# A change to a kernel

A Trainium2 kernel in raw Bass. Each change is traced through the code before it is run; then its result is given, and at the end why.

## The inputs

From the reference program:

~~~python
kernel_name = 'mk_conv_preact_d2_conv_nhwc128_r4_1607e8'
~~~

The reference program's inputs, by name, type and shape:

~~~text
x: float32 [1, 96, 96, 32]
L0_conv_mask: float32 [1, 96, 96]
L0_conv_ln_gamma: float32 [32]
L0_conv_ln_beta: float32 [32]
L0_conv_w_bias: float32 [4, 32]
L0_conv_wq: float32 [4, 32, 32]
L0_conv_wk: float32 [4, 32, 32]
L0_conv_wv: float32 [4, 32, 32]
L0_conv_wg: float32 [4, 32, 32]
L0_conv_bg: float32 [4, 32]
L0_conv_wo: float32 [32, 128]
L0_conv_bo: float32 [32]
L1_conv_mask: float32 [1, 96, 96]
L1_conv_ln_in_w: float32 [32]
L1_conv_ln_in_b: float32 [32]
L1_conv_a_g_w: float32 [32, 32]
L1_conv_a_g_b: float32 [32]
L1_conv_a_p_w: float32 [32, 32]
L1_conv_a_p_b: float32 [32]
L1_conv_b_g_w: float32 [32, 32]
L1_conv_b_g_b: float32 [32]
L1_conv_b_p_w: float32 [32, 32]
L1_conv_b_p_b: float32 [32]
L1_conv_g_w: float32 [32, 32]
L1_conv_g_b: float32 [32]
L1_conv_ln_out_w: float32 [32]
L1_conv_ln_out_b: float32 [32]
L1_conv_z_w: float32 [32, 32]
L1_conv_z_b: float32 [32]
~~~

## The kernel

This version passes the check below. Parts that the changes do not touch are left out, as marked.

~~~python
from contextlib import ExitStack
import concourse.bass as bass
from concourse import mybir
N = 96
C = 32
H = 4
HD = H * C
COPIES = 4
P = 128
TOKENS = N * N
GROUP = 4
BLOCKS = N // GROUP
GN = GROUP * N
CHUNKS = 4
CB = BLOCKS // CHUNKS
BODY = 8
SLOTS = 4
GATES = 3
VALUES = 2
PW = (GATES + VALUES) * C
BANK = 512
QUADS = BLOCKS // 4
TRI_BANKS = C // GROUP
FIRST_STACK = 4
STORES = 3
EPS = 1e-5
INF = 1e9
def triangle_kernel(nc, x, mask0, gamma0, beta0, w_bias, wq, wk, wv, wg, bg, wo, bo,
# ... lines 29 to 32 left out
    ALU = mybir.AluOpType
    ACT = mybir.ActivationFunctionType
    AX = mybir.AxisListType
    ctx = ExitStack()
    with ctx:
        def sb(name, shape, dt=f32):
            return ctx.enter_context(nc.sbuf_tensor(name, shape, dt))
        def sem(name):
            return ctx.enter_context(nc.semaphore(name))
# ... lines 42 to 46 left out
        gate_sb = sb("gate_sb", [N, BLOCKS, GROUP, C])
        x_stack = sb("x_stack", [P, GROUP, BLOCKS, N], f32r)
# ... lines 49 to 67 left out
        bo_row = sb("bo_row", [N, C])
        norm_in = sb("norm_in", [6, C])
        norm_wide = sb("norm_wide", [6, C, GROUP])
        gb = sb("gb", [P, 6])
        rows_in = sb("rows_in", [2, PW + C])
        mask_in = sb("mask_in", [N, N])
        mask1_in = sb("mask1_in", [N, N])
        mask_v = sb("mask_v", [N, N])
        mask_parts = sb("mask_parts", [N, 2, H, N])
        mask1_t = sb("mask1_t", [N, N])
        w_all = sb("w_all", [P, 3 * HD + H + 6 + C])
        w_hi = sb("w_hi", [P, 3 * HD], f32r)
        wa_st = sb("wa_st", [P, HD], f32r)
        wv_st = sb("wv_st", [P, HD], f32r)
        wg_st = sb("wg_st", [P, HD], f32r)
        table = sb("table", [1, 5])
        tri_st = sb("tri_st", [P, PW], f32r)
        members = sb("members", [P, GROUP])
        wb_diag = sb("wb_diag", [P, H, GROUP])
        w_wide = sb("w_wide", [H, C, GROUP])
        wo_t = sb("wo_t", [HD, C])
        tri_g = sb("tri_g", [P, GROUP, GATES * C])
        tri_v = sb("tri_v", [P, GROUP, VALUES * C])
        tri_z = sb("tri_z", [P, GROUP, C])
        tri_b = sb("tri_b", [P, PW + C], f32r)
        rows_hi = sb("rows_hi", [2, PW + C], f32r)
        lo_row = sb("lo_row", [2, 1])
        ones_r = sb("ones_r", [P, N], f32r)
        stat = sb("stat", [P, QUADS + 6])
        tok = sb("tok", [N, 4, BLOCKS, GROUP])
        u_split = sb("u_split", [P, 2, 2, GN], f32r)
        xs = sb("xs", [P, 2, GROUP, N], f32r)
        u_st = sb("u_st", [P, 2, H, GROUP, N], f32r)
        pair_bias = sb("pair_bias", [N, H, N])
        bias_hi = sb("bias_hi", [P, H, N], f32r)
        bias_lo = sb("bias_lo", [P, 2, GROUP, H, N], f32r)
        neg_max = sb("neg_max", [N, BODY, H])
        den = sb("den", [N, BODY, H])
        rden = sb("rden", [N, BODY, H])
        probs = sb("probs", [N, SLOTS, H, N])
        probs_t = sb("probs_t", [P, 2, H, N])
        v_sb = sb("v_sb", [P, 2, GROUP, HD])
        g_sb = sb("g_sb", [HD, 2, GROUP, N])
        o_sb = sb("o_sb", [HD, 2, GROUP, N])
# ... lines 112 to 115 left out
        SHARED = max(3 * BLOCKS * N, 2 * C * N + BLOCKS * N)
# ... lines 117 to 121 left out
        x_parts = shared[:, BLOCKS * N:3 * BLOCKS * N].rearrange("p (t b j) -> p t b j", t=2, j=N)
        ab = shared[0:N, 0:2 * C * N].rearrange("k (t h i) -> k t h i", t=2, h=C)
        zn_t = shared[:, 2 * C * N:2 * C * N + BLOCKS * N].rearrange("p (b j) -> p b j", j=N)
        tn_t = zn_t
        blocks_t = square.rearrange("j b f c -> j (b f c)").rearrange("j (b c f) -> j b c f", c=C, f=GROUP)
        squared_d = work.rearrange("j b f c -> j (b f c)").rearrange("j (b c f) -> j b c f", c=C, f=GROUP)
        def by_blocks(v):
            return v.rearrange("j b f c -> j (b f c)").rearrange("j (b c f) -> j b c f", c=C, f=GROUP)
        tri_t, tri_centered, tri_squares = by_blocks(xt), by_blocks(work), by_blocks(square)
        tri_sums = o_sb[0:N].rearrange("j s f n -> j (s f n)")[:, 0:TRI_BANKS * N].rearrange(
            "j (n t) -> j n t", n=TRI_BANKS)
        free = g_sb.rearrange("p s f n -> p (s f n)")
        z_const = free[0:N, 0:HD]
        z_centering = free[:, HD:2 * HD]
        z_scaled = free[:, 2 * HD:3 * HD]
        z_centered = free[:, 3 * HD:4 * HD]
        beta_wide = free[:, 4 * HD:4 * HD + N]
        gate_const = v_sb[0:N].rearrange("j s i c -> j s (i c)").rearrange("j s (b f c) -> j s b f c", f=GROUP, c=C)
        mask_flat = maps[0:2 * GROUP].rearrange("p t b f c -> p (t b f c)").rearrange(
            "p (b n) -> p b n", b=BLOCKS)
        gates_ab, masked = (probs.rearrange("j s h k -> j (s h k)")[:, t * 3 * HD * VALUES:(t + 1) * 3 * HD * VALUES]
                            .rearrange("j (s f c) -> j s f c", s=3, f=GROUP) for t in range(2))
        bias_t = gate_sb[0:GROUP * H].rearrange("p b f c -> p (b f c)")[:, 0:BLOCKS * N].rearrange(
            "p (b j) -> p b j", j=N)
        banks = [ctx.enter_context(nc.psum_tensor(f"bank{n}", [P, BANK], f32)) for n in range(8)]
        bank_ug = banks[0]
        bank_v = banks[1]
        bank_w = banks[7]
        bank_stat = banks[6]
        bank_t = banks[2]
        bank_o = banks[3]
        bank_s = banks[4:8]
        x_loaded = [sem(f"x_loaded{f}") for f in range(GROUP)]
        weights_loaded = sem("weights_loaded")
        weights2_loaded = sem("weights2_loaded")
        ident_zeroed = sem("ident_zeroed")
        ident_made = sem("ident_made")
        zeroed = sem("zeroed")
        consts_made = sem("consts_made")
        dve_chain = sem("dve_chain")
        wq_scaled = sem("wq_scaled")
        widened = sem("widened")
        scales_ready = sem("scales_ready")
        prep_mm = sem("prep_mm")
        prep_copied = sem("prep_copied")
        prep2_mm = sem("prep2_mm")
        prep2_copied = sem("prep2_copied")
        rows_split = sem("rows_split")
        mask_split = sem("mask_split")
        mask_spread = sem("mask_spread")
# ... lines 172 to 185 left out
        normed = sem("normed")
# ... lines 187 to 193 left out
        gates_masked = sem("gates_masked")
# ... lines 195 to 232 left out
        proj_done = sem("proj_done")
        gates_ready = sem("gates_ready")
        ab_ready = sem("ab_ready")
# ... lines 236 to 241 left out
        def row(v):
            return v.rearrange("(o c) -> o c", o=1)
        def need(eng, s, value):
            if not isinstance(value, int) or value > 0:
                eng.wait_ge(s, value)
# ... lines 247 to 249 left out
        S_AHEAD, T_BEHIND, PV_BEHIND = 2, 3, 4
        U_AHEAD = 3
        Y_AFTER = 2 * GROUP + 1
        STEPS = N - GROUP + Y_AFTER + 2
        def live(r, m):
            return 0 <= BODY * r + m < N if isinstance(r, int) else True
        def group(r, m):
            return r * (BODY // GROUP) + m // GROUP
        def par(m):
            return (m // GROUP) % 2
        def uses(r, m):
            return r + m // BODY + 1
        def run_steps(eng, step):
            for m in range(BODY):
                step(0, m)
            with eng.Fori(1, N // BODY - 2) as r:
                for m in range(BODY):
                    step(r, m)
            for s in range(N - 2 * BODY, STEPS):
                step(s // BODY, s % BODY)
        BIAS_AFTER = 3
        RAW_EARLY = 4
        def raw_bank(q, layer):
            return (q + 4 * layer) % 8
        ZN_AHEAD = 3
        Z_AFTER = 2
        W_ALL = 3 * HD + H + 6 + C
        CONSTS = 4
        STAGED = 6
        ZEROED = 4
        WEIGHT_DMAS = 16 * (9 + len(norm_rows))
        WEIGHT2_DMAS = 16 * (3 + len(tri_weights) + len(tri_biases))
        def gate_bank(b):
            return banks[(4, 0, 1)[b % 3]]
        def value_bank(b):
            return banks[(2, 3, 5)[b % 3]]
        def z_bank(q):
            return banks[4 + q] if q < 4 else banks[q - 2]
        def scale_gates(eng, q):
            at = slice(4 * q, 4 * q + 4)
            return eng.tensor_tensor(gate_sb[:, at], gate_sb[:, at],
                                     tok[:, 3, at].unsqueeze(3).to_broadcast([N, 4, GROUP, C]), ALU.mult)
        block = ctx.enter_context(nc.Block())
        @block.sync
        def _(sp):
            for f in range(GROUP):
                sp.dma_start(xt[:, :, f, :],
                             x[0, f * BLOCKS:(f + 1) * BLOCKS].rearrange("b j c -> j b c")).then_inc(x_loaded[f], 16)
            for n, v in enumerate(norm_rows):
                sp.dma_start(norm_in[n:n + 1, :], row(v)).then_inc(weights_loaded, 16)
            sp.dma_start(mask1_in[:, :], mask1[0]).then_inc(weights2_loaded, 16)
            sp.dma_start(tri_in2[:, :], b_p_w).then_inc(weights2_loaded, 16)
            sp.dma_start(wz_in[:, :], z_w).then_inc(weights2_loaded, 16)
            for n, w in enumerate(tri_weights):
                sp.dma_start(tri_in[n * C:(n + 1) * C, :], w).then_inc(weights2_loaded, 16)
            for n, v in enumerate(tri_biases):
                sp.dma_start(rows_in[:, n * C:(n + 1) * C], row(v).to_broadcast([2, C])).then_inc(weights2_loaded, 16)
            def stack(at, blocks, done):
                for k in range(COPIES):
                    sp.dma_start(x_stack[k * C:(k + 1) * C, :, bass.ds(at, blocks), :].bitcast(f32).rearrange("c f b j -> c f (b j)"),
                                 x_parts[:, k % 2, bass.ds(at, blocks), :].rearrange("p b j -> p (b j)")).then_inc(done, 16)
            sp.wait_ge(parts_ready, FIRST_STACK // 4)
# ... lines 312 to 322 left out
            def stage(g, p):
                sp.dma_start(xs[:, p].bitcast(f32),
                             x_stack[:, :, bass.ds(g, 1), :].rearrange("p f b j -> p f (b j)").bitcast(f32)
                             ).then_inc(staged[p], 16)
                sp.dma_start(bias_lo[N:N + 2, p].bitcast(f32).rearrange("t f h k -> t f (h k)"),
                             mask_flat[:, bass.ds(g, 1), :]).then_inc(staged[p], 16)
                for t, split_done in enumerate((u_hi, u_lo)):
                    sp.wait_ge(split_done, g + 1)
                    for k in (2 * t, 2 * t + 1):
                        sp.dma_start(
                            u_st[k * C:(k + 1) * C, p].bitcast(f32).rearrange("c h f k -> c h (f k)"),
                            u_split[:, p, t].bitcast(f32)).then_inc(staged[p], 16)
            def step_sp(r, m):
                if m % GROUP or not live(r, m + GROUP):
                    return
                g = group(r, m) + 1
                need(sp, scores_done, GROUP * (g - 1))
                stage(g, par(m + GROUP))
                if m == 0 and live(r, BODY + GROUP * (FIRST_STACK - 2)):
                    need(sp, stacked_more, 16 * COPIES * r)
                    stack(2 * r + FIRST_STACK, 2, stacked_more)
# ... lines 344 to 362 left out
        def _(pool):
# ... lines 364 to 374 left out
            over_heads = mask_v[:, None, :].to_broadcast([N, H, N])
            pool.tensor_scalar(mask_v[:, :], mask_in[:, :], -1.0, INF, ALU.add, ALU.mult).then_inc(mask_split, 1)
            pool.wait_ge(mask_split, 1)
            pool.tensor_copy(mask_parts[:, 0].bitcast(f32r), over_heads).then_inc(mask_split, 1)
# ... lines 379 to 387 left out
            def normalise(r, m):
                if not live(r, m):
                    return
                pool.wait_ge(rden_ready, BODY * r + m + 1)
                pool.tensor_tensor(probs[:, m % SLOTS], probs[:, m % SLOTS],
                                   rden[:, m, :].unsqueeze(2).to_broadcast([N, H, N]),
                                   ALU.mult).then_inc(probs_ready, 1)
            run_steps(pool, normalise)
            for q in range(1, QUADS):
# ... lines 397 to 400 left out
            for q in range(QUADS):
                at = slice(4 * q, 4 * q + 4)
                pool.wait_ge(gates_ready, 2 * (4 * q + 4))
                constant = z_const.rearrange("j (f c) -> j f c", f=GROUP)[:, None, :, :].to_broadcast([N, 4, GROUP, C])
                pool.tensor_tensor(gate_const[:, q % 2], gate_sb[:, at], constant, ALU.mult).then_inc(const_gated, 1)
                pool.wait_ge(const_gated, 2 * q + 1)
                pool.tensor_tensor(res[:, at], res[:, at], gate_const[:, q % 2], ALU.add).then_inc(const_gated, 1)
# ... lines 408 to 412 left out
        def _(act):
# ... lines 414 to 420 left out
            act.dma_start(bg_col[:, :], bg.rearrange("h (d o) -> (h d) o", o=1)).then_inc(weights_loaded, 16)
            act.dma_start(bo_row[:, :], row(bo).to_broadcast([N, C])).then_inc(weights_loaded, 16)
            def raw_copy(q, layer):
                act.wait_ge(raw_transposed, QUADS * layer + q + 1)
                act.activation(raw_t[:, 4 * q:4 * q + 4].rearrange("p b j -> p (b j)"),
                               banks[raw_bank(q, layer)][:, 0:GN], ACT.Copy,
                               accum_out=stat[:, q:q + 1]).then_inc(raw_copied, 1)
            def load_table(n, function):
                act.activation(table[:, n:n + 1], ident[0:1, 0:1], function)
            def norm_front(layer):
# ... lines 431 to 442 left out
                for q in range(QUADS):
                    act.wait_ge(d_done, QUADS * layer + q + 1)
                    act.activation(squared_d[:, 4 * q:4 * q + 4].rearrange("j b c f -> j (b c f)"),
                                   banks[q][0:N, :], ACT.Square).then_inc(d_squared, 1)
                    if not layer and q < GROUP:
                        second_diagonals(q)
                if layer:
                    act.wait_ge(z_prep_mm, 1)
                    act.activation(z_centered, bank_w[:, 0:HD], ACT.Copy)
                    act.activation(z_const, bank_w[0:N, HD:2 * HD], ACT.Copy).then_inc(z_prep_copied, 1)
                act.wait_ge(var_ready, 2 * layer + 2)
                act.activation(tok[:, 2], tok[:, 1], ACT.Sqrt).then_inc(root_ready, 1)
            def first_weights():
                act.wait_ge(weights_loaded, WEIGHT_DMAS)
                act.activation(wq_in[:, :, :], wq_in[:, :, :], ACT.Copy, scale=float(C) ** -0.5).then_inc(wq_scaled, 1)
                act.activation(w_wide[0:H], wb_in[:, :].unsqueeze(2).to_broadcast([H, C, GROUP]), ACT.Copy)
                act.activation(norm_wide[:, :, :], norm_in[:, :].unsqueeze(2).to_broadcast([6, C, GROUP]),
                               ACT.Copy).then_inc(widened, 1)
            def first_copies():
                act.wait_ge(prep_mm, 1)
                act.activation(w_all[:, :], bank_w[:, 0:W_ALL], ACT.Copy).then_inc(prep_copied, 1)
                act.wait_ge(weights2_loaded, WEIGHT2_DMAS)
                for n, w in enumerate((tri_in[:, :], tri_in2[:, :], wz_in[:, :])):
                    rows = w.shape[0]
                    act.activation(w_wide2[0:rows, n], w.unsqueeze(2).to_broadcast([rows, C, GROUP]),
                                   ACT.Copy).then_inc(widened, 1)
            def second_diagonals(f):
                of = members[:, f:f + 1]
                act.wait_ge(prep2_mm, 1)
                act.activation(tri_g[:, f, :], bank_w[:, 0:GATES * C], ACT.Copy, scale=of)
                act.activation(tri_v[:, f, :], bank_w[:, GATES * C:PW], ACT.Copy, scale=of)
                act.activation(tri_z[:, f, :], bank_w[:, PW:PW + C], ACT.Copy, scale=of)
                if f == GROUP - 1:
                    act.activation(mask1_t[:, :], bank_w[0:N, PW + C:PW + C + N], ACT.Copy).then_inc(prep2_copied, 1)
            act.wait_ge(ident_made, 1)
            load_table(0, ACT.Sqrt)
            norm_front(0)
            load_table(1, ACT.Exp)
            act.wait_ge(tri_stack_mm, 1)
            act.wait_ge(stacks_made, 3)
            act.activation(w_all[:, 0:PW], bank_w[:, 0:PW], ACT.Copy).then_inc(tri_stack_copied, 1)
            act.wait_ge(consts_made, CONSTS)
            act.wait_ge(prep_copied, 1)
            for f in range(GROUP):
                act.activation(wb_diag[:, :, f], w_all[:, 3 * HD:3 * HD + H], ACT.Copy, scale=members[:, f:f + 1])
            act.activation(gb[:, :], w_all[:, 3 * HD + H:3 * HD + H + 6], ACT.Copy).then_inc(scales_ready, 1)
            act.wait_ge(scales_ready, 1)
            for b in range(QUADS + BIAS_AFTER):
                if b < QUADS:
                    act.wait_ge(transposed, b + 1)
                    act.activation(x_t[:, 4 * b:4 * b + 4, :].rearrange("p b j -> p (b j)"), banks[6 + b % 2][:, 0:GN],
                                   ACT.Identity, scale=gb[:, 0:1], bias=gb[:, 1:2]).then_inc(x_t_ready, 1)
                if b >= BIAS_AFTER:
                    q = b - BIAS_AFTER
                    act.wait_ge(bias_mm, q + 1)
                    act.activation(bias_t[:, 4 * q:4 * q + 4, :].rearrange("p b j -> p (b j)"),
                                   banks[q][0:GROUP * H, 0:GN], ACT.Copy).then_inc(bias_copied, 1)
            def high_part(g, p):
                act.wait_ge(u_done, g + 1)
                act.activation(u_split[:, p, 0], bank_ug[:, 0:GN], ACT.Copy).then_inc(u_hi, 1)
            def step_act(r, m):
                if not live(r, m):
# ... lines 505 to 519 left out
            def gate_of(g, p):
                act.wait_ge(g_done, g + 1)
                act.activation(g_sb[:, p].rearrange("p i q -> p (i q)"), bank_ug[:, 0:GN], ACT.Tanh,
                               scale=0.5, bias=bg_half[:, 0:1]).then_inc(g_ready, 1)
            high_part(0, 0)
            act.activation(bg_half[:, :], bg_col[:, :], ACT.Copy, scale=0.5)
            act.activation(wo_t[:, :], w_all[:, 3 * HD + H + 6:W_ALL], ACT.Copy, scale=0.5)
            high_part(1, 1)
            act.wait_ge(bias_ready, 1)
            act.activation(bias_lo[0:N, 1], bias_lo[0:N, 0, 0:1].bitcast(f32).to_broadcast([N, GROUP, H, N]),
                           ACT.Copy).then_inc(bias_copy, 1)
            act.wait_ge(staged[0], 16 * STAGED)
            high_part(2, 0)
            run_steps(act, step_act)
            load_table(2, ACT.Sqrt)
            norm_front(1)
            load_table(3, ACT.Sigmoid)
            def zn_copy(q):
                act.wait_ge(transposed, QUADS + q + 1)
                act.activation(zn_t[:, 4 * q:4 * q + 4, :].rearrange("p b j -> p (b j)"), banks[6 + q % 2][:, 0:GN],
                               ACT.Identity, scale=gb[:, 2:3], bias=gb[:, 3:4]).then_inc(zn_ready, 1)
                if q:
                    act.wait_ge(zn_ready, q + 1)
                    act.activation(zn_hi[:, q - 1], zn_t[:, 4 * q:4 * q + 4, :].rearrange("p b j -> p (b j)"),
                                   ACT.Copy).then_inc(zn_hi_ready, 1)
            for q in range(ZN_AHEAD):
                zn_copy(q)
            for b in range(BLOCKS):
                if 0 < b <= QUADS - ZN_AHEAD:
                    zn_copy(ZN_AHEAD + b - 1)
                act.wait_ge(proj_done, 2 * b + 1)
                need(act, gates_masked, b - 2)
                gates = gate_bank(b)[0:N, 0:GATES * HD].rearrange("p (f c) -> p f c", f=GROUP)
                act.activation(gates_ab[:, b % 3], gates[:, :, 0:2 * C], ACT.Sigmoid).then_inc(gates_ready, 1)
                act.activation(gate_sb[:, b], gates[:, :, 2 * C:3 * C], ACT.Sigmoid).then_inc(gates_ready, 1)
            for b in range(TRI_BANKS):
                act.wait_ge(tri_done, b + 1)
                act.activation(tri_t[:, :, b * GROUP:(b + 1) * GROUP, :].rearrange("p b h f -> p h f b"),
                               banks[4 + b % 4][0:N, 0:GN].rearrange("p (h f b) -> p h f b", h=GROUP, f=GROUP),
                               ACT.Copy).then_inc(tri_copied, 1)
            for q in range(QUADS):
                act.wait_ge(block_t, q + 1)
                act.activation(tn_t[:, 4 * q:4 * q + 4, :].rearrange("p b j -> p (b j)"), banks[q % 4][:, 0:GN],
                               ACT.Copy).then_inc(tn_ready, 1)
                n = q - 1
                if 0 <= n < CHUNKS:
                    act.wait_ge(centered, n + 1)
                    act.activation(tri_squares[:, n * CB:(n + 1) * CB], tri_centered[:, n * CB:(n + 1) * CB],
                                   ACT.Square).then_inc(squared, 1)
            act.wait_ge(var_ready, 5)
            act.activation(tok[:, 2], tok[:, 1], ACT.Sqrt).then_inc(root_ready, 1)
        @block.vector
        def _(dve):
            chain = [0]
            def link(ins):
                chain[0] += 1
                ins.then_inc(dve_chain, 1)
                dve.wait_ge(dve_chain, chain[0])
            def split(dst, hi, src, lows):
                return dve.scalar_tensor_tensor(dst, hi.bitcast(f32), lows, src, ALU.mult, ALU.add)
            for k in range(COPIES):
                dve.memset(lo_w[k * C:(k + 1) * C, :], -1.0 if k >= COPIES // 2 else 0.0)
            link(dve.memset(ones_r[:, :].bitcast(f32), 0.0))
            link(dve.memset(tri_b[:, :].bitcast(f32), 0.0))
            link(dve.memset(ones_r[0:2, :].bitcast(f32), 1.0))
            dve.wait_ge(ident_made, 1)
            link(dve.tensor_copy(ident_r[:, :], ident[:, 0:N]))
# ... lines 587 to 591 left out
            dve.tensor_scalar(averaging[:, :, :], per_channel[:, None, :].to_broadcast([P, GROUP, C]), 1.0 / TOKENS,
                              None, ALU.mult).then_inc(consts_made, 1)
            dve.tensor_tensor(centering[:, :, :], ident[:, :].rearrange("p (f c) -> p c f", f=GROUP),
                              per_member[:, None, :].to_broadcast([P, C, GROUP]), ALU.subtract).then_inc(consts_made, 1)
            dve.tensor_scalar(lo_row[:, :], ident[0:2, 1:2], -1.0, None, ALU.mult)
            link(dve.memset(ident_r[N:P, :].bitcast(f32), 0.0))
            dve.memset(ident_r[N:N + 2, :].bitcast(f32), 1.0).then_inc(consts_made, 1)
            def norm_front(src, layer):
                def by_channel(n):
                    return stat[:, QUADS + n:QUADS + n + 1]
                dve.wait_ge(raw_copied, QUADS * (layer + 1))
                dve.tensor_reduce(by_channel(0), stat[:, 0:QUADS], AX.X, ALU.add).then_inc(chan_total, 1)
                dve.wait_ge(chan_mm, 2 * layer + 1)
                dve.tensor_scalar(by_channel(1), bank_stat[:, 0:1], -1.0, None, ALU.mult).then_inc(mean_ready, 1)
                dve.wait_ge(mean_ready, layer + 1)
                dve.tensor_scalar(centered_t, raw_t, by_channel(1), None, ALU.add).then_inc(chan_centered, 1)
                dve.wait_ge(chan_mm, 2 * layer + 2)
                dve.tensor_scalar(by_channel(3), bank_stat[:, 1:2], EPS, None, ALU.add).then_inc(var_ready, 1)
                dve.wait_ge(root_ready, 2 * layer + 1)
                link(dve.reciprocal(by_channel(5), by_channel(4)))
                dve.tensor_scalar(centering_r[:, :, :], centering[:, :, :], by_channel(5), None,
                                  ALU.mult).then_inc(centering_ready, 1)
                if not layer:
                    weight_stacks()
# ... lines 616 to 624 left out
                for q in range(QUADS):
                    at = slice(4 * q, 4 * q + 4)
                    dve.tensor_tensor(blocks_t[:, at], banks[q][0:N, :].rearrange("j (b c f) -> j b c f", c=C, f=GROUP),
                                      tok[:, 3, at].unsqueeze(2).to_broadcast([N, 4, C, GROUP]),
                                      ALU.mult).then_inc(normed, 1)
            def inverse_root(before):
                dve.tensor_scalar(tok[:, 1], tok[:, 0], 1.0 / C, EPS, ALU.mult, ALU.add).then_inc(var_ready, 1)
                dve.wait_ge(root_ready, before + 1)
                link(dve.reciprocal(tok[:, 3], tok[:, 2]))
            def z_preparation():
                dve.scalar_tensor_tensor(z_centering.rearrange("p (c f) -> p c f", f=GROUP),
                                         members[:, None, :].to_broadcast([P, C, GROUP]), -1.0 / C,
                                         ident[:, :].rearrange("p (c f) -> p c f", f=GROUP), ALU.mult, ALU.add)
                dve.tensor_scalar(z_scaled, tri_z[:, :, :].rearrange("p f c -> p (f c)"), gb[:, 4:5], None, ALU.mult)
                dve.tensor_copy(beta_wide, gb[:, 5:6].to_broadcast([P, N])).then_inc(z_prepared, 1)
            def weight_stacks():
                dve.wait_ge(prep_copied, 1)
                link(dve.tensor_copy(w_hi[:, :], w_all[:, 0:3 * HD]))
                for n, dst in enumerate((wa_st, wv_st, wg_st)):
                    to = dst[:, :] if n else dst[:, :].rearrange("p (c h) -> p h c", h=H)
                    hi, w = (t[:, n * HD:(n + 1) * HD] for t in (w_hi, w_all))
                    if not n:
                        hi, w = (v.rearrange("p (h c) -> p h c", h=H) for v in (hi, w))
                    split(to, hi, w, lo_w[:, 0:1]).then_inc(stacks_made, 1)
            def chunk(n):
                return slice(n * CB, (n + 1) * CB)
            def tri_deviations():
                for n in range(TRI_BANKS):
                    dve.wait_ge(tri_copied, n + 1)
                    ins = dve.tensor_reduce(tri_sums[:, n].rearrange("j (b f) -> j b f", f=GROUP),
                                            tri_t[:, :, n * GROUP:(n + 1) * GROUP, :].rearrange("j b c f -> j b f c"),
                                            AX.X, ALU.add)
                link(ins)
                link(dve.tensor_reduce(tok[:, 3].rearrange("j b f -> j (b f)"), tri_sums.rearrange("j n t -> j t n"),
                                       AX.X, ALU.add))
                link(dve.tensor_scalar(tok[:, 1], tok[:, 3], 1.0 / C, None, ALU.mult))
                for n in range(CHUNKS):
                    mean = tok[:, 1, chunk(n)].unsqueeze(2).to_broadcast([N, CB, C, GROUP])
                    dve.tensor_tensor(tri_centered[:, chunk(n)], tri_t[:, chunk(n)], mean,
                                      ALU.subtract).then_inc(centered, 1)
                for n in range(CHUNKS):
                    dve.wait_ge(squared, n + 1)
                    ins = dve.tensor_reduce(tok[:, 0, chunk(n)],
                                            tri_squares[:, chunk(n)].rearrange("j b c f -> j b f c"), AX.X, ALU.add)
                link(ins)
                dve.tensor_scalar(tok[:, 1], tok[:, 0], 1.0 / C, EPS, ALU.mult, ALU.add).then_inc(var_ready, 1)
                dve.wait_ge(root_ready, 5)
                dve.reciprocal(tok[:, 3], tok[:, 2]).then_inc(root_inverted, 1)
                dve.wait_ge(root_inverted, 1)
# ... lines 674 to 683 left out
            link(dve.tensor_copy(w_hi[:, 0:PW], w_all[:, 0:PW]))
            split(tri_st[:, :], w_hi[:, 0:PW], w_all[:, 0:PW], lo_w[:, 0:1]).then_inc(tri_stack_made, 1)
            split(tri_b[0:2, :], rows_hi[:, :], rows_in[:, :], lo_row[:, 0:1]).then_inc(rows_split, 1)
            def low_part(g, p):
                dve.wait_ge(u_hi, g + 1)
                dve.tensor_tensor(u_split[:, p, 1], bank_ug[:, 0:GN], u_split[:, p, 0].bitcast(f32),
                                  ALU.subtract).then_inc(u_lo, 1)
# ... lines 691 to 698 left out
            dve.tensor_copy(bias_lo[0:N, 0, 1:GROUP],
                            bias_lo[0:N, 0, 0:1].bitcast(f32).to_broadcast([N, GROUP - 1, H, N])).then_inc(bias_ready, 1)
            def minus_max(r, m):
                dve.wait_ge(scores_done, BODY * r + m + 1)
                dve.tensor_reduce(neg_max[:, m % BODY, :],
                                  bank_s[m % 4][0:N, 0:H * N].rearrange("p (h k) -> p h k", h=H),
                                  AX.X, ALU.max, negate=True).then_inc(max_ready, 1)
            def step_dve(r, m):
# ... lines 707 to 718 left out
                if n == 2 and live(r, m - 1 - Y_AFTER):
# ... lines 720 to 723 left out
                    rows = res[:, bass.ds(g, 1)].rearrange("p b f c -> p (b f c)")
                    dve.tensor_tensor(rows, bank_ug[0:N, GN:BANK], rows, ALU.add).then_inc(y_added, 1)
                if live(r, m - T_BEHIND):
                    dve.wait_ge(t_done, s - T_BEHIND + 1)
# ... lines 728 to 734 left out
                if n == 3 and live(r, m - GROUP):
                    g, p = group(r, m - GROUP), par(m - GROUP)
                    dve.wait_ge(pv_done, GROUP * g + GROUP)
                    dve.wait_ge(g_ready, g + 1)
                    dve.scalar_tensor_tensor(o_sb[:, p].rearrange("p i q -> p (i q)"),
                                             g_sb[:, p].rearrange("p i q -> p (i q)"), 1.0, bank_o[:, 0:GN],
                                             ALU.add, ALU.mult).then_inc(o_ready, 1)
            minus_max(0, 0)
            run_steps(dve, step_dve)
            dve.wait_ge(y_added, BLOCKS)
            norm_front(res, 1)
            dve.wait_ge(prep2_copied, 1)
            def mask_gates(b):
                dve.wait_ge(gates_ready, 2 * b + 1)
                need(dve, ab_ready, b - 2)
                dve.tensor_tensor(masked[:, b % 3], gates_ab[:, b % 3],
                                  mask1_t[:, :].rearrange("p (f b) -> p f b", f=GROUP)[:, :, b:b + 1]
                                  .to_broadcast([N, GROUP, VALUES * C]), ALU.mult).then_inc(gates_masked, 1)
            mask_gates(0)
            for b in range(BLOCKS):
                if b + 1 < BLOCKS:
                    mask_gates(b + 1)
                dve.wait_ge(proj_done, 2 * b + 2)
                dve.wait_ge(gates_masked, b + 1)
                dve.tensor_tensor(
                    ab.rearrange("k t h (f b) -> k f (t h) b", f=GROUP)[:, :, :, b],
                    value_bank(b)[0:N, 0:VALUES * HD].rearrange("p (f c) -> p f c", f=GROUP),
                    masked[:, b % 3], ALU.mult).then_inc(ab_ready, 1)
            tri_deviations()
            dve.wait_ge(const_gated, 2 * QUADS)
            link(scale_gates(dve, 0))
            for q in range(QUADS):
                at = slice(4 * q, 4 * q + 4)
                dve.wait_ge(z_done, q + 1)
                need(dve, gate_scaled, q)
                link(dve.tensor_tensor(square[:, at],
                                       z_bank(q)[0:N, :].rearrange("p (b f c) -> p b f c", f=GROUP, c=C),
                                       gate_sb[:, at], ALU.mult))
                dve.tensor_tensor(square[:, at], square[:, at], res[:, at], ALU.add).then_inc(out_ready, 1)
        @block.tensor
        def _(pe):
            pe.wait_ge(ident_made, 1)
            def fourfold(bank, at, w, moving):
                for k in range(COPIES):
                    mm = pe.matmul(bank[k * C:(k + 1) * C, at], w, moving, start=True, stop=True)
                return mm
            def wide(w):
                return w.rearrange("p c f -> p (c f)")
            def raw_transposes(src, q, layer):
                for n in range(4):
                    mm = pe.transpose(banks[raw_bank(q, layer)][:, n * N:(n + 1) * N],
                                      src[:, 4 * q + n].rearrange("j f c -> j (f c)"), ident[0:N, 0:N])
                mm.then_inc(raw_transposed, 1)
            def norm_front(src, layer):
                for q in range(layer and RAW_EARLY, QUADS):
# ... lines 790 to 801 left out
                for q in range(QUADS):
                    for n in range(4):
                        mm = pe.matmul(banks[q][0:N, n * HD:(n + 1) * HD], centered_t[:, 4 * q + n, :],
                                       centering_r[:, :, :].rearrange("p c f -> p (c f)"), start=True, stop=True)
                    mm.then_inc(d_done, 1)
                if layer:
                    pe.wait_ge(z_prepared, 1)
                    z_weights = tri_z[:, :, :].rearrange("p f c -> p (f c)")
                    pe.matmul(bank_w[:, 0:HD], z_centering, z_scaled, start=True, stop=True)
                    pe.matmul(bank_w[0:N, HD:2 * HD], ones_r[:, :],
                              tri_b[:, None, PW:PW + C].to_broadcast([P, GROUP, C]), start=True, stop=False)
                    pe.matmul(bank_w[0:N, HD:2 * HD], beta_wide, z_weights, start=False, stop=True).then_inc(z_prep_mm, 1)
            def block_transposes(q, layer, read):
                pe.wait_ge(normed, QUADS * layer + q + 1)
                need(pe, read, q - 1)
                if layer and q == 1:
                    pe.wait_ge(z_prep_copied, 1)
                for n in range(4):
                    mm = pe.transpose(banks[6 + q % 2][:, n * N:(n + 1) * N],
                                      blocks_t[:, 4 * q + n].rearrange("p c f -> p (c f)"), ident[0:N, 0:N])
                mm.then_inc(transposed, 1)
            def first_weights():
                pe.wait_ge(weights_loaded, WEIGHT_DMAS)
                pe.wait_ge(wq_scaled, 1)
                for h in range(H):
                    fourfold(bank_w, slice(h * C, (h + 1) * C), wk_in[:, h, :], wq_in[:, h, :])
                fourfold(bank_w, slice(HD, 2 * HD), wv_in[:, :], ident[:, :])
                fourfold(bank_w, slice(2 * HD, 3 * HD), wg_in[:, :], ident[:, :])
                pe.wait_ge(widened, 1)
                pe.transpose(bank_w[:, 3 * HD:3 * HD + H], wide(w_wide[0:H]), ident[0:H, 0:H])
                pe.transpose(bank_w[:, 3 * HD + H:3 * HD + H + 6], wide(norm_wide[:, :, :]), ident[0:6, 0:6])
                pe.transpose(bank_w[:, 3 * HD + H + 6:W_ALL], wo_in[:, :], ident[0:C, 0:C]).then_inc(prep_mm, 1)
            def second_weights():
                pe.wait_ge(prep_copied, 1)
                for n, (at, rows) in enumerate(((0, HD), (HD, C), (HD + C, C))):
                    pe.wait_ge(widened, n + 2)
                    pe.transpose(bank_w[:, at:at + rows], wide(w_wide2[0:rows, n]), ident[0:rows, 0:rows])
                pe.transpose(bank_w[0:N, PW + C:PW + C + N], mask1_in[:, :], ident[0:N, 0:N]).then_inc(prep2_mm, 1)
            pe.wait_ge(consts_made, CONSTS)
            for f in range(GROUP):
# ... lines 842 to 844 left out
            fourfold(bank_w, slice(0, HD), tri_in[:, :], ident[:, :])
            fourfold(bank_w, slice(HD, PW), tri_in2[:, :], ident[0:C, 0:C]).then_inc(tri_stack_mm, 1)
            pe.wait_ge(tri_stack_copied, 1)
            for b in range(QUADS + BIAS_AFTER - 1):
# ... lines 849 to 858 left out
            def x_block(g):
                return x_stack[:, :, bass.ds(g, 1), :].rearrange("p f b j -> p f (b j)")
            def u_projection(g):
                need(pe, u_lo, g)
                need(pe, g_ready, g - 2)
                pe.matmul(bank_ug[:, 0:GN], wa_st[:, :], x_block(g), start=True, stop=True).then_inc(u_done, 1)
            def scores_of(r, m):
                g, p, i = group(r, m), par(m), m % GROUP
                if i == 0:
                    pe.wait_ge(staged[p], 16 * STAGED * uses(r, m))
                need(pe, exp_done, BODY * r + m - 3)
                scores = bank_s[m % 4][0:N, 0:H * N]
                pe.matmul(scores, xs[:, p, i, :], u_st[:, p, :, i, :], start=True, stop=False)
                pe.matmul(scores, ident_r[:, :], bias_hi[:, :, :].rearrange("p h k -> p (h k)"),
                          start=False, stop=False)
                pe.matmul(scores, ident_r[:, :], bias_lo[:, p, i].rearrange("p h k -> p (h k)"),
                          start=False, stop=True).then_inc(scores_done, 1)
            def step_pe(r, m):
                s = BODY * r + m
# ... lines 878 to 884 left out
                if n == 0 and live(r, m):
                    g, p = group(r, m), par(m)
                    need(pe, v_ready, g)
                    for i in range(GROUP):
                        mm = pe.matmul(bank_v[0:N, i * HD:(i + 1) * HD], xs[:, p, i, :], wv_st[:, :],
                                       start=True, stop=True)
                    mm.then_inc(v_done, 1)
                if n == 1 and live(r, m - Y_AFTER):
                    g, p = group(r, m - Y_AFTER), par(m - Y_AFTER)
# ... lines 894 to 897 left out
                    for i in range(GROUP):
                        mm = pe.matmul(bank_ug[0:N, GN + i * C:GN + (i + 1) * C], o_sb[:, p, i, :], wo_t[:, :],
                                       start=True, stop=True)
                    mm.then_inc(y_done, 1)
                if n == 1 and live(r, m):
                    g = group(r, m)
# ... lines 904 to 912 left out
                if live(r, m - T_BEHIND):
                    pe.wait_ge(probs_ready, s - T_BEHIND + 1)
                    need(pe, t_ready, s - T_BEHIND)
                    for h in range(H):
                        mm = pe.transpose(bank_t[0:N, h * N:(h + 1) * N], probs[:, (m - T_BEHIND) % SLOTS, h, :],
                                          ident[0:N, 0:N])
                    mm.then_inc(t_done, 1)
                if live(r, m - PV_BEHIND):
                    j = m - PV_BEHIND
# ... lines 922 to 926 left out
                    for h in range(H):
                        mm = pe.matmul(bank_o[h * C:(h + 1) * C, i * N:(i + 1) * N],
                                       v_sb[:, p, i, h * C:(h + 1) * C], probs_t[:, j % 2, h, :],
                                       start=True, stop=True)
                    mm.then_inc(pv_done, 1)
            pe.wait_ge(stacked, 16 * COPIES)
            pe.wait_ge(stacks_made, 3)
            u_projection(0)
            u_projection(1)
            pe.wait_ge(zeroed, ZEROED)
            pe.wait_ge(bias_ready, 1)
            scores_of(0, 0)
            pe.wait_ge(bias_ready, 2)
            scores_of(0, 1)
            u_projection(2)
            pe.wait_ge(bias_copy, 1)
            run_steps(pe, step_pe)
            pe.wait_ge(y_added, BLOCKS)
            norm_front(res, 1)
            def project(b):
                need(pe, gates_ready, 2 * b - 4)
                need(pe, ab_ready, b - 2)
                for bank, w, at, width in ((gate_bank(b), tri_g, 0, GATES * C),
                                           (value_bank(b), tri_v, GATES * C, VALUES * C)):
                    to = bank[0:N, 0:GROUP * width]
                    pe.matmul(to, ones_r[:, :], tri_b[:, None, at:at + width].to_broadcast([P, GROUP, width]),
                              start=True, stop=False)
                    if b < 4:
                        mm = pe.matmul(to, zn_t[:, b, :], w[:, :, :].rearrange("p f c -> p (f c)"),
                                       start=False, stop=True)
                    else:
                        for f in range(GROUP):
                            mm = pe.matmul(bank[0:N, f * width:(f + 1) * width], x_stack[:, f, b, :],
                                           tri_st[:, at:at + width], start=False, stop=f == GROUP - 1)
                    mm.then_inc(proj_done, 1)
            pe.wait_ge(rows_split, 1)
            for q in range(QUADS - 1):
                block_transposes(q, 1, zn_ready)
            for b in range(BLOCKS):
                if b == 0:
                    pe.wait_ge(zn_ready, 1)
                elif b % 4 == 0:
                    pe.wait_ge(zn_stacked[b // 4 - 1], 16 * COPIES)
                if b == 4:
                    pe.wait_ge(tri_stack_made, 1)
                if b == 2:
                    block_transposes(QUADS - 1, 1, zn_ready)
                project(b)
            pe.wait_ge(ab_ready, BLOCKS)
            for b in range(TRI_BANKS):
                need(pe, tri_copied, b - 3)
                for n in range(GROUP):
                    h = b * GROUP + n
                    mm = pe.matmul(banks[4 + b % 4][0:N, n * N:(n + 1) * N], ab[:, 1, h, :], ab[:, 0, h, :],
                                   start=True, stop=True)
                mm.then_inc(tri_done, 1)
            pe.wait_ge(tri_copied, TRI_BANKS)
            for q in range(QUADS + Z_AFTER):
                if q < QUADS:
                    need(pe, tn_ready, q - 3)
                    for n in range(4):
                        mm = pe.transpose(banks[q % 4][:, n * N:(n + 1) * N],
                                          tri_t[:, 4 * q + n].rearrange("p c f -> p (c f)"), ident[0:N, 0:N])
                    mm.then_inc(block_t, 1)
                z = q - Z_AFTER
                if z >= 0:
                    pe.wait_ge(tn_ready, z + 1)
                    for n in range(4):
                        mm = pe.matmul(z_bank(z)[0:N, n * HD:(n + 1) * HD], tn_t[:, 4 * z + n, :], z_centered,
                                       start=True, stop=True)
                    mm.then_inc(z_done, 1)
_INS = ["x", "L0_conv_mask", "L0_conv_ln_gamma", "L0_conv_ln_beta", "L0_conv_w_bias", "L0_conv_wq",
        "L0_conv_wk", "L0_conv_wv", "L0_conv_wg", "L0_conv_bg", "L0_conv_wo", "L0_conv_bo", "L1_conv_mask",
# ... lines 1000 to 1002 left out
def kernel(**inputs):
# ... lines 1004 to 1009 left out
    for name in _INS:
        a = _np.ascontiguousarray(inputs[name])
        arrays[f"in_{name}"] = a
        args.append(nc.dram_tensor(f"in_{name}", a.shape, _mybir.dt.from_np(a.dtype), kind="ExternalInput").ap())
    args.append(nc.dram_tensor("out_y", inputs["x"].shape, _mybir.dt.float32, kind="ExternalOutput").ap())
# ... lines 1015 to 1018 left out
~~~

## The check

Each version is built for the chip and then run in the instruction-level simulator with its race detector on. The run must end, and the outputs must be finite and agree with the reference within bounds. A version can fail by a data race, a semaphore race, a deadlock, NaN or inf, wrong values, a read of memory that it has not written, or a refusal by the build. The simulator fills memory that was never written with NaN and refuses most reads of bytes that still belong to an earlier tile.

## Change 1, to the kernel above

~~~diff
--- before.py
+++ after.py
@@ -86,8 +86,7 @@
         wb_diag = sb("wb_diag", [P, H, GROUP])
         w_wide = sb("w_wide", [H, C, GROUP])
         wo_t = sb("wo_t", [HD, C])
-        tri_g = sb("tri_g", [P, GROUP, GATES * C])
-        tri_v = sb("tri_v", [P, GROUP, VALUES * C])
+        tri_gv = sb("tri_gv", [P, GROUP, PW])
         tri_z = sb("tri_z", [P, GROUP, C])
         tri_b = sb("tri_b", [P, PW + C], f32r)
         rows_hi = sb("rows_hi", [2, PW + C], f32r)
@@ -143,7 +142,8 @@
                             .rearrange("j (s f c) -> j s f c", s=3, f=GROUP) for t in range(2))
         bias_t = gate_sb[0:GROUP * H].rearrange("p b f c -> p (b f c)")[:, 0:BLOCKS * N].rearrange(
             "p (b j) -> p b j", j=N)
-        banks = [ctx.enter_context(nc.psum_tensor(f"bank{n}", [P, BANK], f32)) for n in range(8)]
+        psum = ctx.enter_context(nc.psum_tensor("psum", [P, 8 * BANK], f32))
+        banks = [psum[:, n * BANK:(n + 1) * BANK] for n in range(8)]
         bank_ug = banks[0]
         bank_v = banks[1]
         bank_w = banks[7]
@@ -279,10 +279,12 @@
         ZEROED = 4
         WEIGHT_DMAS = 16 * (9 + len(norm_rows))
         WEIGHT2_DMAS = 16 * (3 + len(tri_weights) + len(tri_biases))
-        def gate_bank(b):
-            return banks[(4, 0, 1)[b % 3]]
-        def value_bank(b):
-            return banks[(2, 3, 5)[b % 3]]
+        def projection_banks(b):
+            return 2 * ((b + 2) % 3)
+        def projections(b, at):
+            n = projection_banks(b)
+            pairs = psum[0:N, n * BANK:(n + 2) * BANK].rearrange("p (a x) -> p a x", a=2)[:, :, 0:2 * PW]
+            return pairs.rearrange("p a (f c) -> p a f c", f=2)[:, :, :, at]
         def z_bank(q):
             return banks[4 + q] if q < 4 else banks[q - 2]
         def scale_gates(eng, q):
@@ -469,8 +471,7 @@
             def second_diagonals(f):
                 of = members[:, f:f + 1]
                 act.wait_ge(prep2_mm, 1)
-                act.activation(tri_g[:, f, :], bank_w[:, 0:GATES * C], ACT.Copy, scale=of)
-                act.activation(tri_v[:, f, :], bank_w[:, GATES * C:PW], ACT.Copy, scale=of)
+                act.activation(tri_gv[:, f, :], bank_w[:, 0:PW], ACT.Copy, scale=of)
                 act.activation(tri_z[:, f, :], bank_w[:, PW:PW + C], ACT.Copy, scale=of)
                 if f == GROUP - 1:
                     act.activation(mask1_t[:, :], bank_w[0:N, PW + C:PW + C + N], ACT.Copy).then_inc(prep2_copied, 1)
@@ -547,11 +548,12 @@
             for b in range(BLOCKS):
                 if 0 < b <= QUADS - ZN_AHEAD:
                     zn_copy(ZN_AHEAD + b - 1)
-                act.wait_ge(proj_done, 2 * b + 1)
+                act.wait_ge(proj_done, b + 1)
                 need(act, gates_masked, b - 2)
-                gates = gate_bank(b)[0:N, 0:GATES * HD].rearrange("p (f c) -> p f c", f=GROUP)
-                act.activation(gates_ab[:, b % 3], gates[:, :, 0:2 * C], ACT.Sigmoid).then_inc(gates_ready, 1)
-                act.activation(gate_sb[:, b], gates[:, :, 2 * C:3 * C], ACT.Sigmoid).then_inc(gates_ready, 1)
+                act.activation(gates_ab[:, b % 3].rearrange("j (a f) c -> j a f c", a=2),
+                               projections(b, slice(0, VALUES * C)), ACT.Sigmoid).then_inc(gates_ready, 1)
+                act.activation(gate_sb[:, b].rearrange("j (a f) c -> j a f c", a=2),
+                               projections(b, slice(VALUES * C, GATES * C)), ACT.Sigmoid).then_inc(gates_ready, 1)
             for b in range(TRI_BANKS):
                 act.wait_ge(tri_done, b + 1)
                 act.activation(tri_t[:, :, b * GROUP:(b + 1) * GROUP, :].rearrange("p b h f -> p h f b"),
@@ -754,12 +756,12 @@
             for b in range(BLOCKS):
                 if b + 1 < BLOCKS:
                     mask_gates(b + 1)
-                dve.wait_ge(proj_done, 2 * b + 2)
+                dve.wait_ge(proj_done, b + 1)
                 dve.wait_ge(gates_masked, b + 1)
                 dve.tensor_tensor(
-                    ab.rearrange("k t h (f b) -> k f (t h) b", f=GROUP)[:, :, :, b],
-                    value_bank(b)[0:N, 0:VALUES * HD].rearrange("p (f c) -> p f c", f=GROUP),
-                    masked[:, b % 3], ALU.mult).then_inc(ab_ready, 1)
+                    ab.rearrange("k t h (a f b) -> k a f (t h) b", a=2, f=2)[:, :, :, :, b],
+                    projections(b, slice(GATES * C, PW)),
+                    masked[:, b % 3].rearrange("k (a f) c -> k a f c", a=2), ALU.mult).then_inc(ab_ready, 1)
             tri_deviations()
             dve.wait_ge(const_gated, 2 * QUADS)
             link(scale_gates(dve, 0))
@@ -946,25 +948,24 @@
             def project(b):
                 need(pe, gates_ready, 2 * b - 4)
                 need(pe, ab_ready, b - 2)
-                for bank, w, at, width in ((gate_bank(b), tri_g, 0, GATES * C),
-                                           (value_bank(b), tri_v, GATES * C, VALUES * C)):
-                    to = bank[0:N, 0:GROUP * width]
-                    pe.matmul(to, ones_r[:, :], tri_b[:, None, at:at + width].to_broadcast([P, GROUP, width]),
+                for a in range(2):
+                    to = banks[projection_banks(b) + a][0:N, 0:2 * PW]
+                    pe.matmul(to, ones_r[:, :], tri_b[:, None, 0:PW].to_broadcast([P, 2, PW]),
                               start=True, stop=False)
                     if b < 4:
-                        mm = pe.matmul(to, zn_t[:, b, :], w[:, :, :].rearrange("p f c -> p (f c)"),
+                        mm = pe.matmul(to, zn_t[:, b, :], tri_gv[:, 2 * a:2 * a + 2, :].rearrange("p f c -> p (f c)"),
                                        start=False, stop=True)
                     else:
-                        for f in range(GROUP):
-                            mm = pe.matmul(bank[0:N, f * width:(f + 1) * width], x_stack[:, f, b, :],
-                                           tri_st[:, at:at + width], start=False, stop=f == GROUP - 1)
-                    mm.then_inc(proj_done, 1)
-            pe.wait_ge(rows_split, 1)
+                        for f in range(2):
+                            mm = pe.matmul(to[:, f * PW:(f + 1) * PW], x_stack[:, 2 * a + f, b, :], tri_st[:, :],
+                                           start=False, stop=f == 1)
+                mm.then_inc(proj_done, 1)
             for q in range(QUADS - 1):
                 block_transposes(q, 1, zn_ready)
             for b in range(BLOCKS):
                 if b == 0:
                     pe.wait_ge(zn_ready, 1)
+                    pe.wait_ge(normed, 2 * QUADS)
                 elif b % 4 == 0:
                     pe.wait_ge(zn_stacked[b // 4 - 1], 16 * COPIES)
                 if b == 4:
~~~

### Trace

1. Hunks in order.
- SBUF: `tri_g` and `tri_v` become one `tri_gv` [P, 4, 160].
- PSUM: eight bank tensors become one `psum` [P, 4096] f32, with `banks[n]` as 512-column views.
- Helpers: `gate_bank`/`value_bank` become `projection_banks(b)` and `projections(b, at)`.
- ScalarE `second_diagonals`: one copy of `bank_w[:, 0:PW]` replaces two.
- ScalarE gate loop: waits `proj_done` b+1, and both sigmoids read a two-bank view.
- VectorE loop: waits `proj_done` b+1, reads values from the same two banks, writes `ab` with split (a f).
- TensorE `project`: two banks, 320 columns each, one increment per b. `rows_split` wait removed. `pe.wait_ge(normed, 2 * QUADS)` added at b == 0.

2. `tri_gv`: total bytes per partition are 4·160·4 = 2560, equal to 1536 + 1024 before. The writer is `act.activation(tri_gv[:, f, :], bank_w[:, 0:PW], ...)` for f = 0..3. Columns 0:96 are the former gates and 96:160 the former values. The reader takes `tri_gv[:, 2 * a:2 * a + 2, :]`, 320 contiguous columns. These copies precede the second front on ScalarE, whose later increments (`root_ready`, `zn_ready`) lead to the readers, and that queue is FIFO. Name, bytes and order all agree.

3. PSUM tensor: 4096·4 = 16 KiB per partition, exactly the eight banks. Each view starts at n·2 KiB. A matmul output `to` is [96, 320], 1280 bytes inside one bank. The Trainium skill (PSUM page) limits a matmul output to one bank, and this keeps it. The sub-slices f·160 stay in it too.

4. Accumulation: for each a, the `start=True` matmul clears the bank's bits and writes columns 0:320. For b < 4 one matmul adds 320 columns. For b ≥ 4, f = 0 adds 0:160 and f = 1 adds 160:320. The second bank has its own start. No start comes between a group's members in the same bank. Bias: `tri_b[:, None, 0:PW]` repeated twice gives [gates, values] for both members, matching `tri_st[:, :]`, which is 160 wide. Dtype pairings are those of the old matmuls: `ones_r`/`tri_b` f32r, `x_stack`/`tri_st` f32r, `zn_t` with plain f32 weights.

5. Index check for `projections`: for b = 0, n = 4; view columns 2048:3072, a step 512, then f step 160, c within `at`. Slices: 0:64 ab gates, 64:96 output gate, 96:160 values. Member = 2a + f, matching `x_stack[:, 2 * a + f, b, :]`. Destination `gates_ab[:, b % 3]` is [96, 4, 64] split to [96, 2, 2, 64]; `gate_sb[:, b]` splits to [96, 2, 2, 32]. For `ab`, the 96 columns are (a=2, f=2, b=24), so member 2a+f at block b lands at (2a+f)·24 + b, as before. (t h) = 64 matches the 64 masked channels. Values agree.

6. Are the operands legal? Each has a partition dim plus three free dims. The printed `normed` tensor_tensor already uses three free dims, [N, 4, C, GROUP]. The VectorE product has one PSUM input (values) and one SBUF input (`masked`), within the one-PSUM-input rule. Reading across two banks in one VectorE or ScalarE instruction is allowed by the Trainium skill's advanced details page on reading multiple PSUM banks.

7. Semaphore counts. `proj_done` rises once per b, on the last matmul of a = 1. Matmuls complete in program order, so value b+1 covers both banks. First trip: ScalarE waits 1. Middle b = 10: 11. Last b = 23: 24, total 24 increments. VectorE uses the same values. The printed code leaves no old 2·b wait on it.

8. Bank reuse. b = 0 → 4,5; b = 1 → 0,1; b = 2 → 2,3; b = 3 → 4,5. At b = 3 TensorE needs `gates_ready` ≥ 2, both sigmoids of b = 0, and `ab_ready` ≥ 1, its value read. At b = 23, banks 2,3 were last used by b = 20: `gates_ready` ≥ 42 and `ab_ready` ≥ 21 cover it.

9. Entry at b = 0. The second front's centred data sits in banks 0..5. The VectorE `normed` reads of those six banks end at count 12. The transposes for q = 0..4 reach only 11, leaving bank 5. Bank 5 is now written at b = 0, and `pe.wait_ge(normed, 2 * QUADS)` requires 12. ScalarE's squares on these banks precede `root_ready`, which precedes `normed`. Bank 5 is closed by the added wait.

10. Can the added wait hang? `normed` 7..12 come from VectorE's layer-1 front, which needs `root_ready` and earlier matmuls only, no projection. `block_transposes(4)` needs `zn_ready` 3, supplied by the three leading `zn_copy` calls. `block_transposes(5)` at b = 2 needs 4, supplied by ScalarE at its b = 1 before `proj_done` 2 is awaited, with b = 0 already projected. No cycle.

11. Removed `pe.wait_ge(rows_split, 1)`: who now orders `tri_b[0:2]`? VectorE writes it in `split(tri_b[0:2, :], ...)`, long before its second front. TensorE reads it after `pe.wait_ge(z_prepared, 1)` in its front, and after `normed` 12 in projection. Both increments are attached to later VectorE instructions on the strict FIFO, with intervening `link` waits for completion of later chain members. The write has completed by then.

12. Shared banks: ScalarE's second sigmoid and VectorE's value read now touch the same two banks. For b ≤ 22, VectorE runs `mask_gates(b + 1)` first, waiting `gates_ready` ≥ 2b+3, so the second sigmoid of b (2b+2) is complete. At b = 23 there is no such call; only `gates_ready` 47 was seen, and 48 is not awaited. So two reads of banks 2,3 have no semaphore between them. The PSUM page says even read-read overlap collides. Do they meet in time? After 47, ScalarE goes straight to a 128-element read, while VectorE first masks 256 elements and multiplies 256 elements for b = 22. The sigmoid, roughly 0.3 µs, should end before the b = 23 read. Neither access writes PSUM, so no data hazard follows; the residue is a thin collision risk.

13. Exit: the tri matmuls write banks 4..7 after `ab_ready` 24. Banks 4,5 were last read for b = 21, whose sigmoids end at 44, below the 47 that mask 23 required. Banks 0..3 are rewritten after `tri_copied` 8, which ScalarE issues after all sigmoids. Closed.

14. Left out: parts of kernel, norm_front, step_act, step_dve and step_pe; nothing is assumed from them. Weighing: values, counts and reuse agree. The riskiest new access is the bank 5 write at b = 0, closed by `pe.wait_ge(normed, 2 * QUADS)`. The unordered read pair at b = 23 is the one remaining doubt, a possible bank conflict rather than a certain one. The forecast is a pass.

Verdict before the run: it passes the check (chance of passing: 76 in 100).

### Result

The version failed with a data race.

~~~text
PsumBankConflict: PSUM bank conflict (core 0): DVE READ(psum) and the earlier Activation READ(psum) both use PSUM bank 2, partitions 0-31, and nothing orders them: the earlier instruction is Activation instruction #573 and engine DVE is only synchronized with Activation instructions through #572.
Prior Instruction I-998 : ACT Activation out=[dt.float32@gate_sb_set+2944:[[3072, 96], [1, 128]]] in=[dt.float32@psum_set+1088:[[4096, 96], [512, 2], [160, 2], [1, 32]], 0, 1, 0] func=ActivationFunctionType.Sigmoid  update:S[gates_ready]++1
Current Instruction I-1715 : DVE TensorTensor wait:S[gates_masked]>=24 out=[dt.float32@shared_set+23:[[8448, 96], [24, 4], [96, 64]]] in=[dt.float32@psum_set+1120:[[4096, 96], [512, 2], [160, 2], [1, 64]], dt.float32@probs_set+1280:[[1536, 96], [1, 256]]] op=AluOpType.mult  update:S[ab_ready]++1
~~~

## Trying a fix

Step 12 found it: Activation #573, writing `gate_sb` at 2944 = 23·128, is the second sigmoid of b = 23, the 48th `gates_ready`; DVE is synchronized through #572, the 47th. Its bank 2 read needs `gates_ready` at 2b + 2 before the product; there, every b is covered.

~~~diff
--- before.py
+++ after.py
@@ -758,4 +758,5 @@
                     mask_gates(b + 1)
                 dve.wait_ge(proj_done, b + 1)
+                dve.wait_ge(gates_ready, 2 * b + 2)
                 dve.wait_ge(gates_masked, b + 1)
                 dve.tensor_tensor(
~~~

At b = 23 the new wait asks for 48, the full count of 24 · 2 increments, so both sigmoids finish before VectorE reads banks 2 and 3. For b up to 22, `mask_gates(b + 1)` already waited for 2b + 3, so nothing tightens. The second sigmoid of b needs only `proj_done` and `gates_masked` from earlier trips, so no cycle arises. The remaining risk is a fault in the tail after the failing read, which the changed lines hardly touch. Chance of passing: 91 in 100.

The patched version passed the check.

The check passes, so the pair at b = 23 is ordered in the simulator; the patched version was not run on a chip. The patch cures the fault and gives up only the last trip's overlap. The kept `proj_done` wait is redundant, and was so before the patch: `mask_gates(b)` waits for `gates_ready` 2b + 1, whose sigmoid waits for `proj_done` b + 1. "needs only `proj_done` and `gates_masked` from earlier trips" is false: `proj_done` b + 1 is the same trip's, and `zn_copy` waits for `transposed` on trips 1 to 3. The conclusion stands, since `project(23)` waits on VectorE only for `ab_ready` 21.

## Why change 1 failed

The Trainium skill's PSUM page decides the case: two engines on one bank and quadrant at the same time collide, read against read included. Before the change, block 23's gates lay in bank 1 and its values in bank 5, so the product needed no order after the second sigmoid. On a chip the missing order harms only if the reads overlap in time, which was not run; colliding readers mostly get wrong data.

The trace in hindsight. Step 12 found the exact pair, then set it aside: "should end before the b = 23 read" and "a thin collision risk". It let a duration estimate stand in for an order, and the race detector asks for an order. The loop guard `if b + 1 < BLOCKS` drops the covering wait at b = 23 whatever the timing. It is true that neither access writes PSUM, but the conclusion "so no data hazard follows" is false by the PSUM page, where colliding reads mostly return wrong data.

Step 14 then ranked the pair as "a possible bank conflict rather than a certain one", though the missing wait was certain from the printed lines, and the check fails on the missing order alone. Step 14's "nothing is assumed from them" is false too: step 11 rests on where `z_preparation` is called, and no printed line calls it. In step 10, "needs `root_ready` and earlier matmuls only" leaves out the printed wait for `raw_copied`, which ScalarE raises; no cycle comes of that. The counts and reuse in steps 7, 8, 9 and 13 hold.

To carry over. When a change moves data that two engines access into one PSUM bank and quadrant, check that a semaphore orders even read against read on every trip, above all the last, where a look-ahead call that supplied the wait is skipped; an estimate of durations is not an order.
